# Conditioning attention, then two rotary attention and gated feed-forward layers

A Trainium2 kernel in raw Bass, and a series of changes to it. Each change is traced through the code, then its result is given.

For each sequence the kernel runs a 16-head conditioning attention and then two layers, each with normalized rotary attention and a GELU-gated feed-forward block, and it stores the rows with the residual added. The work is cut into four streams of steps (`A`, `R`, `S`, `N`), and every compute engine walks its own letter string that interleaves them, with different sequences in flight at once. The tensor engine writes PSUM banks that the streams divide among themselves; the vector and scalar engines evacuate them, Pool does side arithmetic, and SP issues the DMAs. Engines are ordered only by semaphores, whose per-sequence targets `upto` computes as the sequence number times a per-sequence count plus an offset. Setup has a conditioning part and a later `layers_setup` part, gated by `layers_loaded`, `setup_layers`, `setup_b` and `setup_done`.

## The inputs

The reference program's inputs, by name, type and shape:

~~~text
x: float32 [32, 256, 256]
fside_BxSxS_0: float32 [32, 256, 256]
itok_B_18_1004: int32 [32]
L0_cond_Wq: float32 [256, 256]
L0_cond_bq: float32 [256]
L0_cond_Wk: float32 [256, 256]
L0_cond_bk: float32 [256]
L0_cond_Wv: float32 [256, 256]
L0_cond_bv: float32 [256]
L0_cond_Wo: float32 [256, 256]
L0_cond_bo: float32 [256]
L0_cond_b_prev: float32 [1, 1, 256]
L0_cond_b_self: float32 [1, 1, 256]
L0_ffn_wqkv: float32 [2, 256, 1536]
L0_ffn_q_scale: float32 [2, 64]
L0_ffn_k_scale: float32 [2, 64]
L0_ffn_wo: float32 [2, 512, 256]
L0_ffn_ln_g: float32 [2, 256]
L0_ffn_ln_b: float32 [2, 256]
L0_ffn_w1: float32 [2, 256, 1364]
L0_ffn_b1: float32 [2, 1364]
L0_ffn_w2: float32 [2, 682, 256]
L0_ffn_b2: float32 [2, 256]
~~~

## The kernel

This version passes the check below. Parts that the changes do not touch are left out, as marked.

~~~python
from contextlib import ExitStack
import numpy as np
import concourse.bass as bass
from concourse import mybir
F32 = mybir.dt.float32
BF16 = mybir.dt.bfloat16
I32 = mybir.dt.int32
ALU = mybir.AluOpType
ACT = mybir.ActivationFunctionType
AX_X = mybir.AxisListType.X
P = 128
N = 256
D = 256
KD = D // P
TILES = N // P
CH = 16
CDH = D // CH
VW = 32
C_SCALE = 1.0 / np.sqrt(CDH)
TERMS = 6
PACK = TERMS * CDH + 1
PARTS = 3
KPACK = PACK + PARTS
CPB = 8
GROUP = P // VW
GROUPS = CH // GROUP
LAG = 8
SOFT = 4
DEPTH = 2
FH = 8
FDH = 64
INNER = FH * FDH
HP = INNER // P
HID = int(D * 4 * 2 / 3)
HFULL = HID // P
HREST = HID - HFULL * P
HK = HFULL + 1
GREST = 64
LASTW = GREST + HREST
W1T = 2 * HFULL + 1
QK_SCALE = 8.0
NEG = -1.0e30
LN_EPS = 1e-5
NORM_FLOOR = 1e-24
C_IDENT = 0
C_MASK = C_IDENT + P
C_POS = C_MASK + 3 * P
C_COS = C_POS + N
C_SIN = C_COS + TILES * 2 * FDH
C_COLS = C_SIN + TILES * 2 * FDH
ACT_TURNS = (1, 3, 5, 7)
def rotate_steps(l):
    def project(t):
        return [("qk", (l, t, c)) for c in range(2)]
    return (project(0) + [("rotate", (l, 0)), ("combine", (l, 0))] + project(1)
            + [("rotate", (l, 1))] + [("turn", (l, 0, s)) for s in range(2)]
            + [("combine", (l, 1))] + [("turn", (l, 1, s)) for s in range(2)])
def attention_steps(l):
    steps = [("value_rows", (l, t)) for t in range(TILES)] + [("scores", (l, 0)), ("scores", (l, 1))]
    for p in range(HP):
        steps += [("normalize", (l, p)), ("turn_probs", (l, 2 * p)), ("turn_probs", (l, 2 * p + 1))]
        steps += [("scores", (l, p + 2))] if p + 2 < HP else []
        steps += [("weigh", (l, p))]
    return steps + [("out_proj", (l, m)) for m in range(KD)]
def attention_banks():
    uses = []
    for name, (l, n) in attention_steps(0):
        uses += [(name, 2 * n), (name, 2 * n + 1)] if name == "scores" else [(name, n)] if name != "normalize" else []
    return uses
def feed_forward_steps(l):
    return ([("mean", (l, 0)), ("variance", (l, 0))] + [("hidden", (l, f)) for f in range(HK)]
            + [("down", (l, m)) for m in range(KD)])
def head_steps():
    steps = []
    for u in range(CH + LAG + 2):
        if u < CH:
            steps.append(("score", u))
            if u % GROUP == GROUP - 1:
                steps.append(("split", u // GROUP))
        if u % GROUP == 1 and GROUP < u < CH + GROUP:
            steps.append(("turn_max", u // GROUP - 1))
        if LAG <= u < CH + LAG:
            steps.append(("prob", u - LAG))
        if u >= LAG + GROUP and (u - LAG) % GROUP == 1:
            steps.append(("value", (u - LAG) // GROUP - 1))
    return steps
CONDITION = ([("rows", 0), ("project", 0), ("part", 1), ("project", 1), ("project", 2), ("turn_q", 0), ("part", 0),
              ("project", 3), ("project", 4), ("own_key", 0)]
             + head_steps() + [("mix", n) for n in range(3)])
ROTATE = [rotate_steps(l) for l in range(DEPTH)]
ATTEND = [attention_steps(l) for l in range(DEPTH)]
FEED = [feed_forward_steps(0), feed_forward_steps(1) + [("finish", 0)]]
CONDITIONING = {name for name, n in CONDITION}
SCRATCH = 8192
ORDER = dict(
    PE=((57, 24, 27, 1),
        "SSARASNSSASASARSARSAANARRNNSAANNAANAASAARASSSRANAAASASSSANSAASSAARSARAANARRASRNAASRASSARNARRNASSAASA"
        "ARSSSAASSRASAANNSNNNSSNSSAASSARSAASSARSRNRARSRANSA"),
    DVE=((56, 22, 27, 1),
        "SRRRRAASASSASSASAANSARNARSRARNANSSNAAAAAASANNAASSSSAAAASAARASSSSAASNRRNARRRRARNAAAASSNASASAASAAAASAS"
        "SSAASASRAANNSANNASNAARNSAARSSSSRSRSRSRSSNRNNAASNSS"),
    Activation=((56, 24, 26, 0),
        "NASASSAAARSASANSAAARNNRAAAASARSSANRAANSNNSAASAASSSRSSASASSASSAARNAARSNARAARNRAASRANARASASSAAARSASAAS"
        "RSSRARSSANANNRNNRNSNSSSSNAAASSSSNAASAARASARSSRRRAS"),
    Pool=((57, 10, 22, 0),
        "RRSSSSRRRRSSRSSRRRRNNNAARRNARANNNSSSSRANSASSSAASASSRRRRNNAAAAAAASSSSASAASSSASSSSSSSSSSSSSSSSSSSSSARR"
        "AAAAANNNRRNNAAAAAAARNNAAANNANANAAAAAAAAAAAAAAAAAAA"),
)
HEAD = dict(
    PE=(
        "AAAAAAAAAAAAAAAAAAAAAAAAAAAAAAAAAAAAAAAAAAAAAAAAAAAAAAAAAARARRAAARRSARARASAARRRRAARAAAAASAASAAAAAAAA"
        "ASAAAAAAAAAAASSAAASAAAASSSSAAASAAAASSASSSSSSASSASANARAANAARSAARRRNRARRSANARARANARAANAANARAANSAAANASA"
        "NASSSASAASAARASSSAASAAASASASSRAARRASARSSASAASRAASRASAAARASRARRASRNASA"),
    DVE=(
        "AARARAAAAAAAAAAAAAAAAASAAAAAAAAAAAAAAAAAAAAAAAAAAAAAASAAAAAAAAAARAAARARRRARRARAAAAAAAARARSAAAAAAAAAA"
        "AARAAAAASAASARASAAAAASASAAAAAASSASSSSSSSSASASAASSSASNAAAAAANRARRRRNASAAAARNNASARARRRARNAANAANAAASNAS"
        "SRSSNAAASAASSAAAASAAASSSASASAAAAASAASASAAAASRSRRAAASSSRRRRARSAASNS"),
    Activation=(
        "AAAAAAAAAAAAAAAAAAAAAAAAAAAAAAAAAAAAAAAAAAAAAAAAAAAAAAAAAARAARRRRAAAARRARRRRAAAAAARAASAASSAAAAAAAAAA"
        "AAAAAAAAAAAASASAASSAASAASSAASASAAASSSSSAASSSSASANASRAANRAAAAARSRRSRRNRRAAAAAAASANNANRRANRNANAAAASAAS"
        "ASSNSAAAAASASASAASASRAASASSSSARARASAASSSRRASAAARSAAASARARSRAARARSR"),
    Pool=(
        "RRASSAASAASASSASSSSSSSAAAASAAAAAAAAAAAAAAAAAAAAAAAAAAAAASAASAAAAARAAAAAARRRSSAAASSSSAAASSSSSSSSSASSS"
        "SSASSASSSSSSSSAARRRRRAAAAAAAAAAAAAAAAAARAAAARAAAAAAAAAAAAANNANANNRNNNNANAAAAAAAAAAAAAAAAAARRRRAAAAAR"
        "RAAAAAARRAAAAAAAAAAAAAAAAAAAAAAAAAAAAAAAAAAAAAAAA"),
)
TAIL = dict(
    PE=(
        "SSRSSSSRSRSSRSRSNSSSSSSSRSSRNSNRSRRSNRNRNSNSNSNNRSSNSRSSSRRRNSNRSNNNNSNSRSSNSSSSSNSSRSRRNRSRSNSSSSSS"
        "NSSSSSNSNNNNSSNNSSSSSSSNRNRSRRRNNRRSRNRNRRNRSNSNSSSSSSSSSNSSSSSSSSSNSSNNNNNNNNNNN"),
    DVE=(
        "ASSSSSSSRSSSSSSSSSRRRSNSSRSSRSRRNRNRRRSNNNSNSRNRNRNSSSSSSRNRSRRRSNNSNSNSNNRSSSSSRSRSNNRSSNSSNSSSSSSS"
        "RNRSSSSSNNNNSNNSSSSSSSSRRSNNSSNNRNNRRRRRNNRRNSSNRSSRSSSSSSSNSSNSSSSSSNSSSNNNNNNNNNNN"),
    Activation=(
        "ASRNSSSSSSSSRSRRRSSSSSNSSSSSRSNRSRRSRNRNRSNNNNSSNSNRSSNRRRSSSRNNSRNSNNNNNSSSSSSSNSSRSRRSSSNRRRSSSSNS"
        "SSSSSSNNNNNNSSSSNSSSSSNSSNRNRRRRNNRRRSNRRSNRNRNNNSSSSSSSSSSSSSSSNSSSSSSSSNNNNNNNNNNN"),
    Pool=(
        "RSSRSRSRSSSSSSSRSSSSRRRRRSSNNNNNRRRRRRRSSSSNRRNSRSNNSRSNRRNRRRSSNRNRSSSSRRNNSSSSSSSSNSSRRNNNSSSSSRSS"
        "SSNNRNNRRRRRRSNNSNNNNNNNNNNNSNSNSNRNSNNRRRRSSSSNSRNSSNSSSNSSSSNSSRSRSRSSSSNSNSNSSSRSSSSNNNSSSSSSSSSS"
        "S"),
)
STREAMS = dict(
    A=[(0,) + step for step in CONDITION],
    R=[(1 + l,) + step for l in range(DEPTH) for step in ROTATE[l]],
    S=[(1 + l,) + step for l in range(DEPTH) for step in ATTEND[l]],
    N=[(1 + l,) + step for l in range(DEPTH) for step in FEED[l]])
def passes_of(engine):
    cuts, letters = ORDER[engine]
    lists = {}
    for letter, cut in zip(STREAMS, cuts):
        steps = STREAMS[letter]
        lists[letter] = [(lag + 1, name, n) for lag, name, n in steps[cut:]] + steps[:cut]
    return lists, letters
def body_of(engine):
    lists, letters = passes_of(engine)
    taken = {letter: iter(steps) for letter, steps in lists.items()}
    body = [next(taken[letter]) for letter in letters]
    assert len(body) == sum(len(steps) for steps in STREAMS.values())
    return body
def edge_of(engine, passes, letters, seqs):
    lists = passes_of(engine)[0]
    taken = {letter: [(i - lag, name, n) for i in passes for lag, name, n in steps if 0 <= i - lag < seqs]
             for letter, steps in lists.items()}
    assert sorted(letters) == sorted(letter for letter, steps in taken.items() for step in steps)
    taken = {letter: iter(steps) for letter, steps in taken.items()}
    return [next(taken[letter]) for letter in letters]
LAST = dict(PE=(0, "mix", 2), DVE=(0, "mix", 1), Activation=(0, "mix", 2), Pool=(0, "split", GROUPS - 1))
LAGS = 3
PER = dict(
    rows_loaded=32, res_loaded=16, out_stored=16,
    in_turned=2, in_copied_dve=1, in_copied_act=1,
    projected=5, biased=4, query_turned=1, self_product=1, self_score=TILES, self_floor=1,
    key_high=KD, query_high=1, key_rest=KD, query_rest=1, key_mid=1, query_mid=1, key_low=1, query_low=1,
    cq_placed=16 * TERMS, ck_placed=16 * (TERMS + 1),
    c_scored=CH, c_max=CH, c_shift=GROUPS, c_split=4 * GROUPS, m_turned=GROUPS, m_copied=GROUPS, m_loaded=16 * GROUPS,
    c_turned=CH, c_probs=CH, c_pv=CH, co_copied=GROUPS, co_turned=1, self_arg=1, self_prob=1, c_mix=5,
    attn_turned=1, attn_copied=1, cond_out=1, x_start=KD,
    out_turned=1, out_ready=1,
)
PER_LAYER = dict(
    qk=TILES * 2, qk_copied=TILES * 2, squared=TILES, v_out=TILES, v_copied=TILES,
    sum_squares=TILES, floored=TILES, inv_norm=TILES, rot_cos=TILES,
    rot_sin=TILES * 2, rotated=TILES, k_scaled=TILES,
    qk_turned=TILES * 2, q_ready=TILES, k_ready=TILES,
    scored=FH, masked=FH * 2, neg_max=HP, probs=FH * 2,
    inv_sum=HP, probs_scaled=FH * 2, p_turned=FH, p_copied_act=len(ACT_TURNS), p_copied_dve=FH - len(ACT_TURNS),
    pv=FH, o_copied=HP, wo_out=KD, x_attn=KD,
    x_added=1, mean=1, centered=1, dev_squared=1, dev_added=1, variance=1, std=1,
    rstd=1, normed=1, w1_out=HK, gelu=HK, geglu=HK,
    w2_out=KD, x_ffn=KD
)
def adaln_ffn_kernel(nc, x, side, lens, wq, bq, wk, bk, wv, bv, cwo, bo, b_prev, b_self,
                     wqkv, q_scale, k_scale, wo, ln_g, ln_b, w1, b1, w2, b2, consts, out,
                     seqs):
    with ExitStack() as ctx:
        def sb(name, shape, dt=F32):
            return ctx.enter_context(nc.sbuf_tensor(name, shape, dt))
        def sem(name):
            return ctx.enter_context(nc.semaphore(name))
        cst = sb("cst", [P, C_COS])
        ident = cst[:, C_IDENT:C_IDENT + P]
# ... lines 202 to 234 left out
        def shifted(x):
            return x[:, :, :].rearrange("p k t -> p (k t)")[:, 1:1 + KD * N].rearrange("p (k t) -> p k t", k=KD)
        def by_dim(ap):
            return ap.rearrange("p (j b d) -> p b d j", j=CH // 2, b=2)
        def in_order(ap):
            return ap.rearrange("p (b d j) -> p b d j", j=CH // 2, b=2)
        class Area:
            def __init__(self, name, cols):
                self.ap, self.at, self.cols = sb(name, [P, cols]), 0, cols
            def take(self, cols):
                self.at += cols
                assert self.at <= self.cols, (self.at, self.cols)
                return self.ap[:, self.at - cols:self.at]
# ... lines 248 to 310 left out
        ps = ctx.enter_context(nc.psum_tensor("ps", [P, 8, 512], F32))
        R0, T0, N0, C0 = 0, 1, 4, 6
        S = {name: sem(name) for name in PER}
        SL = [{name: sem(f"{name}_{l}") for name in PER_LAYER} for l in range(DEPTH)]
        cond_loaded = sem("cond_loaded")
        layers_loaded = sem("layers_loaded")
        setup_pool = sem("setup_pool")
        setup_wide = sem("setup_wide")
        setup_b = sem("setup_b")
        setup_layers = sem("setup_layers")
        setup_done = sem("setup_done")
        COND_LOADS = 12
        LAYER_LOADS = 12 * DEPTH + 3
        def upto(seq, name, n):
            return seq * (PER[name] if name in PER else PER_LAYER[name]) + n
        TURNING = [(name, n) for name, n in head_steps() if name in ("score", "turn_max", "prob", "value")]
        def c_bank(name, n):
            return C0 + TURNING.index((name, n)) % 2
        BANKS = attention_banks()
        def t_bank(name, n):
            return T0 + BANKS.index((name, n)) % 3
        def previous(l, seq):
            first = isinstance(seq, int) and seq <= 1 and l == 0
            if first:
                return (0, 0) if seq == 1 else None
            if l == 0:
                return 1, seq - 2
            if isinstance(seq, int) and seq == seqs - 1:
                return 1, seq - 1
            return 0, seq + 1
        def run(eng, engine, step, layers_setup):
            body = body_of(engine)
            steps = edge_of(engine, range(LAGS), HEAD[engine], seqs)
            for i in range(LAGS, seqs):
                steps += [(i - lag, name, n) for lag, name, n in body]
            steps += edge_of(engine, range(seqs, seqs + LAGS), TAIL[engine], seqs)
            for seq, name, n in steps:
                step(seq, name, n)
                if (seq, name, n) == LAST[engine]:
                    layers_setup()
        def copy_probs(eng, copy, seq, l, h):
            if h >= 4:
                eng.wait_ge(SL[l]["pv"], upto(seq, "pv", h - 3))
            eng.wait_ge(SL[l]["p_turned"], upto(seq, "p_turned", h + 1))
            copy(pT[:, h % 4, :], ps[:, t_bank("turn_probs", h), 0:3 * P]).then_inc(
                SL[l]["p_copied_act" if h in ACT_TURNS else "p_copied_dve"], 1)
        block = ctx.enter_context(nc.Block())
        @block.sync
        def _(sp):
            def load(dst, src, loaded, column=False):
                sp.dma_start(dst, src, allow_slow_non_contiguous=column).then_inc(loaded, 16)
            def row(v, width):
                return v.rearrange("(a n) -> a n", a=1).broadcast_to([P, width])
            def load_rows(seq):
                sp.dma_start(x_rows[:, :, :], x[bass.ds(seq, 1)].rearrange(
                    "b (t p) d -> p (b t) d", p=P)).then_inc(S["rows_loaded"], 16)
                sp.dma_start(f_rows[:, :, :], side[bass.ds(seq, 1)].rearrange(
                    "b (t p) d -> p (b t) d", p=P)).then_inc(S["rows_loaded"], 16)
            def load_residual(seq):
                sp.dma_start(res_rows[:, :, :], x[bass.ds(seq, 1)].rearrange(
                    "b (t p) d -> p (b t) d", p=P)).then_inc(S["res_loaded"], 16)
# ... lines 372 to 379 left out
            load(bcol[:, 0:2], b_prev.rearrange("a b (k p) -> p (a b k)", p=P), cond_loaded, True)
            load(bcol[:, 2:4], b_self.rearrange("a b (k p) -> p (a b k)", p=P), cond_loaded, True)
            load(lens_i, lens.rearrange("(p a) -> p a", a=1), cond_loaded, True)
            load_rows(0)
            load_residual(0)
            sp.wait_ge(setup_pool, 14)
            load(turns, consts[:, C_COS:C_COLS], layers_loaded)
            for l in range(DEPTH):
                load(wqkv_s[:, l], wqkv[l].rearrange("(k p) n -> p k n", p=P), layers_loaded)
                load(wo_s[:, l], wo[l].rearrange("(k p) n -> p k n", p=P), layers_loaded)
                load(w1_s[:, l], w1[l].rearrange("(k p) n -> p k n", p=P), layers_loaded)
                load(w2_s[:, l, 0:HFULL], w2[l, 0:HFULL * P].rearrange("(k p) n -> p k n", p=P), layers_loaded)
                load(w2_s[0:HREST, l, HFULL], w2[l, HFULL * P:HID], layers_loaded)
                load(b1_raw[:, l, 0:HFULL], b1[l, HID:HID + HFULL * P].rearrange("(k p) -> p k", p=P), layers_loaded, True)
                load(b1_raw[:, l, HFULL:2 * HFULL], b1[l, 0:HFULL * P].rearrange("(k p) -> p k", p=P), layers_loaded, True)
                load(b1_raw[0:HREST, l, W1T - 1:W1T],
                     b1[l, HFULL * P:HID].rearrange("(p a) -> p a", a=1), layers_loaded, True)
                load(b1_raw[GREST:LASTW, l, W1T - 1:W1T],
                     b1[l, HID + HFULL * P:2 * HID].rearrange("(p a) -> p a", a=1), layers_loaded, True)
                load(b2_s[:, l, :], b2[l].rearrange("(k p) -> p k", p=P), layers_loaded, True)
                load(ln_gs[:, l, :], ln_g[l].rearrange("(k p) -> p k", p=P), layers_loaded, True)
                load(ln_bs[:, l, :], ln_b[l].rearrange("(k p) -> p k", p=P), layers_loaded, True)
            for s, scales in enumerate((q_scale, k_scale)):
                load(qk_sc[:, :, s, :], scales.rearrange("(a l) d -> a l d", a=1).broadcast_to([P, DEPTH, FDH]), layers_loaded)
            def place(to, placed, made, s, part, seq, terms):
                sp.wait_ge(S[made], upto(seq, made, PER[made]))
                for m in terms:
                    sp.dma_start(to[m * CDH:(m + 1) * CDH, :, :], parts[:, s, part, :]).then_inc(S[placed], 16)
            def place_parts(seq):
                if seq > 0:
                    sp.wait_ge(S["c_turned"], upto(seq, "c_turned", 0))
                sp.dma_start(cKT[PACK - 1:PACK, :, :], key_mask[seq:seq + 1, :].rearrange("p (a t) -> p a t", a=1)
                             .broadcast_to([1, CH, N])).then_inc(S["ck_placed"], 16)
                place(cKT, "ck_placed", "key_high", 1, 0, seq, (0, 1, 5))
                place(cKT, "ck_placed", "key_mid", 1, 1, seq, (2, 3))
                place(cQT, "cq_placed", "query_high", 0, 0, seq, (0, 2, 4))
                place(cKT, "ck_placed", "key_low", 1, 2, seq, (4,))
                place(cQT, "cq_placed", "query_mid", 0, 1, seq, (1, 3))
                place(cQT, "cq_placed", "query_low", 0, 2, seq, (5,))
            def load_maxima(seq):
                for g in range(GROUPS):
                    sp.wait_ge(S["m_copied"], upto(seq, "m_copied", g + 1))
                    sp.dma_start(cQT[PACK:KPACK, GROUP * g:GROUP * (g + 1), :],
                                 m_rows[0:PARTS * GROUP, g, :]).then_inc(S["m_loaded"], 16)
            def store(seq):
                sp.wait_ge(S["out_ready"], upto(seq, "out_ready", 1))
                sp.dma_start(out[bass.ds(seq, 1)].rearrange("b (t p) d -> p (b t) d", p=P),
                             res_rows[:, :, :]).then_inc(S["out_stored"], 16)
                sp.wait_ge(S["out_stored"], upto(seq, "out_stored", 16))
            def next_rows(seq):
                sp.wait_ge(S["in_turned"], upto(seq, "in_turned", 2))
                load_rows(seq + 1)
# ... lines 432 to 443 left out
        def _(pool):
# ... lines 445 to 448 left out
            for one in (X_cond, X_attn[0], X_attn[1], X_ffn):
                nc.gpsimd.memset(one[:, :, 0:1], 0.0).then_inc(setup_pool, 1)
            nc.gpsimd.memset(hid[:, HFULL, :], 0.0).then_inc(setup_pool, 1)
            nc.gpsimd.memset(w2_s[:, :, HFULL, :], 0.0).then_inc(setup_pool, 1)
            nc.gpsimd.memset(cV[:, :, :, CDH:VW], 0.0).then_inc(setup_pool, 1)
            pool.wait_ge(setup_pool, 11)
# ... lines 455 to 459 left out
            pool.wait_ge(setup_done, 1)
            def layers_setup():
                pool.wait_ge(setup_done, 2)
            def cond(seq, name, n):
                if name == "own_key":
                    pool.wait_ge(S["biased"], upto(seq, "biased", 2))
                    nc.gpsimd.tensor_tensor(prod[:, :, :], qk_c[:, :, 0:D], qk_c[:, :, D:2 * D],
                                            ALU.mult).then_inc(S["self_product"], 1)
                if name == "split":
                    g = n
                    unit = ones[:, 0:TILES * GROUP].rearrange("p (t j) -> p t j", t=TILES)
                    shift, rest_m = c_nb[:, :, GROUP * g:GROUP * (g + 1)], m_rest[:, :, GROUP * g:GROUP * (g + 1)]
                    pool.wait_ge(S["c_shift"], upto(seq, "c_shift", g + 1))
                    nc.gpsimd.tensor_tensor(m_parts[:, :, g, 0, :], shift, unit, ALU.mult).then_inc(S["c_split"], 1)
                    pool.wait_ge(S["c_split"], upto(seq, "c_split", 4 * g + 1))
                    nc.gpsimd.tensor_tensor(rest_m, shift, m_parts[:, :, g, 0, :],
                                            ALU.subtract).then_inc(S["c_split"], 1)
                    pool.wait_ge(S["c_split"], upto(seq, "c_split", 4 * g + 2))
                    nc.gpsimd.tensor_tensor(m_parts[:, :, g, 1, :], rest_m, unit, ALU.mult).then_inc(S["c_split"], 1)
                    pool.wait_ge(S["c_split"], upto(seq, "c_split", 4 * g + 3))
                    nc.gpsimd.tensor_tensor(m_parts[:, :, g, 2, :], rest_m, m_parts[:, :, g, 1, :],
# ... lines 481 to 504 left out
            def step(seq, name, n):
                (cond if name in CONDITIONING else layer)(seq, name, n)
# ... lines 507 to 510 left out
            def layers_setup():
                act.wait_ge(setup_done, 2)
# ... lines 513 to 607 left out
            def step(seq, name, n):
                (cond if name in CONDITIONING else layer)(seq, name, n)
            run(act, "Activation", step, layers_setup)
        @block.tensor
        def _(pe):
# ... lines 613 to 624 left out
            def layers_setup():
                pe.wait_ge(setup_layers, 3 * DEPTH)
                for l in range(DEPTH):
                    for c in range(W1T):
                        m = P if c < W1T - 1 else LASTW
                        for k in range(KD):
                            if c < HFULL:
                                lhs = w1_s[:, l, k, HID + c * P:HID + (c + 1) * P]
                            elif c < W1T - 1:
                                lhs = w1_s[:, l, k, (c - HFULL) * P:(c - HFULL + 1) * P]
                            else:
                                lhs = w1_last[:, l, k, :]
                            last = mm(ps[0:m, 3, l * W1T + c:l * W1T + c + 1], lhs, ln_bs[:, l, k:k + 1],
                                      start=(k == 0), stop=(k == KD - 1))
                last.then_inc(setup_b, 1)
                pe.wait_ge(setup_done, 2)
# ... lines 641 to 748 left out
            def free_bank(seq, name, n):
                at = TURNING.index((name, n))
                if at >= 2:
                    was, m = TURNING[at - 2]
                    if was == "score":
                        pe.wait_ge(S["c_max"], upto(seq, "c_max", m + 1))
                    elif was == "turn_max":
                        pe.wait_ge(S["m_copied"], upto(seq, "m_copied", m + 1))
                    elif was == "value":
                        pe.wait_ge(S["co_copied"], upto(seq, "co_copied", m + 1))
                    else:
                        pe.wait_ge(S["c_probs"], upto(seq, "c_probs", m + 1))
            def bank_free(seq, l, name, n):
                at = BANKS.index((name, n))
                if at >= 3:
                    was, m = BANKS[at - 3]
                    if was == "value_rows":
                        pe.wait_ge(SL[l]["v_copied"], upto(seq, "v_copied", m + 1))
                    elif was == "scores":
                        pe.wait_ge(SL[l]["masked"], upto(seq, "masked", 2 * m + 2))
                    elif was == "turn_probs":
                        probs_copied(seq, l, m)
                    elif was == "weigh":
                        pe.wait_ge(SL[l]["o_copied"], upto(seq, "o_copied", m + 1))
            def probs_copied(seq, l, h):
                name = "p_copied_act" if h in ACT_TURNS else "p_copied_dve"
                before = sum((g in ACT_TURNS) == (h in ACT_TURNS) for g in range(h))
                pe.wait_ge(SL[l][name], upto(seq, name, before + 1))
            def layer(seq, name, n):
# ... lines 778 to 877 left out
                elif name == "mean":
# ... lines 879 to 883 left out
                    pe.wait_ge(SL[l]["x_added"], upto(seq, "x_added", 1))
                    mm(ps[:, N0, 0:N], mean_w[:, :], xsum, start=True, stop=True).then_inc(SL[l]["mean"], 1)
                elif name == "variance":
                    pe.wait_ge(SL[l]["dev_added"], upto(seq, "dev_added", 1))
                    mm(ps[:, N0 + 1, 0:N], mean_w[:, :], hsum, start=True, stop=True).then_inc(SL[l]["variance"], 1)
                elif name == "hidden":
                    f = t
                    if f == 0:
                        pe.wait_ge(SL[l]["normed"], upto(seq, "normed", 1))
                    if f >= 2:
                        pe.wait_ge(SL[l]["geglu"], upto(seq, "geglu", f - 1))
                    if f < HFULL:
                        for c, lo in enumerate((HID + f * P, f * P)):
                            for k in range(KD):
                                last = mm(ps[:, N0 + f % 2, c * N:(c + 1) * N], w1_s[:, l, k, lo:lo + P], hn[:, k, :],
                                          start=(k == 0), stop=(k == KD - 1))
                    else:
                        for k in range(KD):
                            last = mm(ps[0:LASTW, N0 + f % 2, 0:N], w1_last[:, l, k, :], hn[:, k, :],
                                      start=(k == 0), stop=(k == KD - 1))
                    last.then_inc(SL[l]["w1_out"], 1)
                elif name == "down":
                    m = t
                    for f in range(HK):
                        if m == 0 and f in (0, HFULL):
                            pe.wait_ge(SL[l]["geglu"], upto(seq, "geglu", HFULL if f == 0 else HK))
                        last = mm(ps[:, N0 + m, 0:N], w2_s[:, l, f, m * P:(m + 1) * P],
                                  hid[:, f, :], start=(f == 0), stop=(f == HK - 1))
                    last.then_inc(SL[l]["w2_out"], 1)
            def step(seq, name, n):
                (cond if name in CONDITIONING else layer)(seq, name, n)
            run(pe, "PE", step, layers_setup)
        @block.vector
        def _(dve):
            V = nc.vector
            dve.wait_ge(setup_pool, 14)
            dve.wait_ge(cond_loaded, 16 * COND_LOADS)
            for s in range(2):
                for k in range(KD):
                    V.tensor_scalar(bwide[:, s, k, :], ones[:, :], bcol[:, 2 * s + k:2 * s + k + 1], None,
                                    ALU.mult).then_inc(setup_wide, 1)
            for i in range(2):
                for k in range(KD):
# ... lines 927 to 929 left out
            V.tensor_tensor(in_order(bias_x[:, 0:D]), in_order(ps[:, 0, 0:D]), by_dim(brow[:, D:2 * D]),
                            ALU.add).then_inc(setup_wide, 1)
            V.tensor_copy(bias_x[:, D:2 * D], brow[:, 2 * D:3 * D]).then_inc(setup_wide, 1)
            V.tensor_tensor(in_order(bias_f[:, D:2 * D]), in_order(ps[:, 1, 0:D]), by_dim(brow[:, D:2 * D]),
                            ALU.add).then_inc(setup_wide, 1)
            V.tensor_tensor(in_order(bias_f[:, 0:D]), in_order(ps[:, 2, 0:D]), by_dim(brow[:, 0:D]),
                            ALU.add).then_inc(setup_wide, 1)
            V.tensor_copy(bias_f[:, 2 * D:3 * D], brow[:, 2 * D:3 * D]).then_inc(setup_wide, 1)
            V.tensor_copy(ident_h[:, :], ident).then_inc(setup_wide, 1)
            V.tensor_copy(lens_f, lens_i).then_inc(setup_wide, 1)
            dve.wait_ge(setup_wide, 15)
            V.tensor_scalar(key_mask[:, :], pos[0:seqs, :], lens_f, NEG, ALU.is_ge, ALU.mult).then_inc(setup_wide, 1)
            dve.wait_ge(setup_b, 2)
            for b in range(KD):
                V.tensor_copy(key_bias[:, b:b + 1], ps[:, 3, b * P:b * P + 1]).then_inc(setup_wide, 1)
            dve.wait_ge(setup_wide, 18)
            V.memset(spare[:, 0, 0:1], 0.0).then_inc(setup_done, 1)
            def layers_setup():
                dve.wait_ge(layers_loaded, 16 * LAYER_LOADS)
                for l in range(DEPTH):
                    V.tensor_copy(w1_last[:, l, :, 0:HREST],
                                  w1_s[:, l, :, HFULL * P:HID]).then_inc(setup_layers, 1)
                    V.memset(w1_last[:, l, :, HREST:GREST], 0.0).then_inc(setup_layers, 1)
                    V.tensor_copy(w1_last[:, l, :, GREST:LASTW],
                                  w1_s[:, l, :, HID + HFULL * P:2 * HID]).then_inc(setup_layers, 1)
                for l in range(DEPTH):
                    for s in range(2):
                        V.tensor_tensor(
                            cos_t[:, l, :, s, :],
                            turns[:, 0:C_SIN - C_COS].rearrange("p (t s d) -> p t s d", t=TILES, s=2)[:, :, s, :],
                            qk_sc[:, l, s:s + 1, :].broadcast_to([P, TILES, FDH]),
                            ALU.mult).then_inc(setup_layers, 1)
                        for b in range(2):
                            lo, ot = b * FDH // 2, (1 - b) * FDH // 2
                            V.tensor_tensor(
                                sin_t[:, l, :, s, lo:lo + FDH // 2],
                                turns[:, C_SIN - C_COS:C_COLS - C_COS].rearrange("p (t s d) -> p t s d", t=TILES, s=2)[
                                    :, :, s, lo:lo + FDH // 2],
                                qk_sc[:, l, s:s + 1, ot:ot + FDH // 2].broadcast_to([P, TILES, FDH // 2]),
                                ALU.mult).then_inc(setup_layers, 1)
                made = 3 * DEPTH + 6 * DEPTH
                dve.wait_ge(setup_layers, made)
                dve.wait_ge(setup_b, 3)
                for l in range(DEPTH):
                    b_in = ps[:, 3, l * W1T:(l + 1) * W1T]
                    V.tensor_tensor(b1_s[:, l, 0:W1T - 1], b_in[:, 0:W1T - 1], b1_raw[:, l, 0:W1T - 1],
                                    ALU.add).then_inc(setup_layers, 1)
                    for lo, hi in ((0, HREST), (GREST, LASTW)):
                        V.tensor_tensor(b1_s[lo:hi, l, W1T - 1:W1T], b_in[lo:hi, W1T - 1:W1T],
                                        b1_raw[lo:hi, l, W1T - 1:W1T], ALU.add).then_inc(setup_layers, 1)
                    for k in range(KD):
                        V.tensor_scalar(w1_s[:, l, k, :], w1_s[:, l, k, :], ln_gs[:, l, k:k + 1], None,
                                        ALU.mult).then_inc(setup_layers, 1)
                        V.tensor_scalar(w1_last[:, l, k, :], w1_last[:, l, k, :], ln_gs[:, l, k:k + 1], None,
                                        ALU.mult).then_inc(setup_layers, 1)
                    made += 3 + 2 * KD
                dve.wait_ge(setup_layers, made)
                V.memset(spare[:, 0, 1:2], 0.0).then_inc(setup_done, 1)
            def heads(ap):
                return ap.rearrange("p (h d) -> p h d", d=CDH)
            def cond(seq, name, n):
# ... lines 991 to 994 left out
                elif name == "project":
# ... lines 996 to 999 left out
                    if n < 3:
                        V.tensor_tensor(qk_c[:, n - 1, :], bank, bias_f[:, 0:2 * D], ALU.add).then_inc(S["biased"], 1)
                    elif n == 3:
                        V.tensor_tensor(cV[:, :, :, 0:CDH], bank.rearrange("p (t h d) -> p t h d", t=TILES, d=CDH),
                                        bias_x[:, D:2 * D].rearrange("p (a h d) -> p a h d", a=1, d=CDH)
                                        .broadcast_to([P, TILES, CH, CDH]), ALU.add).then_inc(S["biased"], 1)
                    else:
                        V.tensor_tensor(cVf[:, :, :], bank.rearrange("p (t c) -> p t c", t=TILES),
                                        bias_f[:, 2 * D:3 * D].rearrange("p (a c) -> p a c", a=1)
                                        .broadcast_to([P, TILES, D]), ALU.add).then_inc(S["biased"], 1)
                elif name == "part":
                    if n == 1:
# ... lines 1012 to 1050 left out
                elif name == "mix":
                    def wide(ap):
                        return ap.rearrange("p t (h a) -> p t h a", a=1).broadcast_to([P, TILES, CH, CDH])
                    def rows(ap):
                        return ap.rearrange("p (t h d) -> p t h d", t=TILES, d=CDH)
                    if n == 0:
# ... lines 1057 to 1065 left out
                        V.tensor_tensor(rows(mix[:, 1, :]), o[:, :, :, 0:CDH], rows(mix[:, 0, :]),
                                        ALU.add).then_inc(S["c_mix"], 1)
                        dve.wait_ge(S["c_mix"], upto(seq, "c_mix", 4))
                        V.tensor_tensor(attn_c[:, :, :].rearrange("p t (h d) -> p t h d", d=CDH),
                                        rows(mix[:, 1, :]), wide(c_r[:, :, :]), ALU.mult).then_inc(S["c_mix"], 1)
                    elif n == 1:
                        dve.wait_ge(S["attn_turned"], upto(seq, "attn_turned", 1))
                        V.tensor_copy(attn_T[:, :, :], ps[:, C0, :].rearrange("p (k t) -> p k t", k=KD)
                                      ).then_inc(S["attn_copied"], 1)
            def layer(seq, name, n):
                if name == "finish":
                    dve.wait_ge(S["res_loaded"], upto(seq, "res_loaded", 16))
                    dve.wait_ge(S["out_turned"], upto(seq, "out_turned", 1))
                    V.tensor_tensor(res_rows[:, :, :], ps[:, N0, :].rearrange("p (t d) -> p t d", t=TILES),
                                    res_rows[:, :, :], ALU.add).then_inc(S["out_ready"], 1)
                    return
                l, t = n[0:2]
                if name == "rotate":
# ... lines 1084 to 1087 left out
                    V.tensor_tensor(ra.rearrange("p (s h d) -> p s h d", s=2, h=FH), qk4,
                                    cos_t[:, l, t].rearrange("p s (a d) -> p s a d", a=1)
                                    .broadcast_to([P, 2, FH, FDH]), ALU.mult).then_inc(SL[l]["rot_cos"], 1)
                    dve.wait_ge(SL[l]["squared"], upto(seq, "squared", t + 1))
                    V.tensor_reduce(ssq[:, l, t, :], rot[t].rearrange("p (h d) -> p h d", d=FDH),
                                    AX_X, ALU.add).then_inc(SL[l]["sum_squares"], 1)
                    dve.wait_ge(SL[l]["sum_squares"], upto(seq, "sum_squares", t + 1))
                    V.tensor_scalar(ssq_f[:, l, t, :], ssq[:, l, t, :], NORM_FLOOR, None,
                                    ALU.max).then_inc(SL[l]["floored"], 1)
                    for s in range(2):
                        swapped = qk4[:, s].rearrange("p h (b d) -> p h b d", b=2)[:, :, ::-1, :]
                        V.tensor_tensor(
                            rot[t][:, s * INNER:(s + 1) * INNER].rearrange("p (h b d) -> p h b d", h=FH, b=2),
                            swapped, sin_t[:, l, t, s].rearrange("p (a b d) -> p a b d", a=1, b=2)
                            .broadcast_to([P, FH, 2, FDH // 2]), ALU.mult).then_inc(SL[l]["rot_sin"], 1)
                    dve.wait_ge(SL[l]["rot_sin"], upto(seq, "rot_sin", 2 * t + 2))
                    V.tensor_tensor(rot[t], ra, rot[t], ALU.add).then_inc(SL[l]["rotated"], 1)
                elif name == "combine":
                    dve.wait_ge(SL[l]["rotated"], upto(seq, "rotated", t + 1))
                    dve.wait_ge(SL[l]["inv_norm"], upto(seq, "inv_norm", t + 1))
                    k3 = rot[t][:, INNER:2 * INNER].rearrange("p (h d) -> p h d", d=FDH)
                    V.tensor_tensor(k3, k3, inv[:, l, t, FH:2 * FH].rearrange("p (h a) -> p h a", a=1)
                                    .broadcast_to([P, FH, FDH]), ALU.mult).then_inc(SL[l]["k_scaled"], 1)
                elif name == "scores":
                    p = t
# ... lines 1113 to 1121 left out
                    V.scalar_tensor_tensor(f_nb[:, l, :, 2 * p:2 * p + 2], f_mx[:, l, :, 2 * p:2 * p + 2], -1.0,
                                           inv[:, l, :, 2 * p:2 * p + 2], op0=ALU.mult,
                                           op1=ALU.mult).then_inc(SL[l]["neg_max"], 1)
                elif name == "normalize":
                    p = t
# ... lines 1127 to 1129 left out
                    for h in (2 * p, 2 * p + 1):
                        for q in range(TILES):
                            lo, hi = (0, P) if q == 0 else (P, 3 * P)
                            V.tensor_scalar(soft[:, h % SOFT, lo:hi], soft[:, h % SOFT, lo:hi],
                                            f_inv[:, l, q, h:h + 1], None, ALU.mult).then_inc(SL[l]["probs_scaled"], 1)
                elif name == "turn_probs" and t not in ACT_TURNS:
                    copy_probs(dve, V.tensor_copy, seq, l, t)
                elif name == "out_proj":
# ... lines 1138 to 1144 left out
                    V.tensor_tensor(X_attn[l][:, m, 1:1 + N], ps[:, t_bank(name, m), 0:N], X_in[l][:, m, 1:1 + N],
                                    ALU.add).then_inc(SL[l]["x_attn"], 1)
                elif name == "mean":
                    dve.wait_ge(SL[l]["x_attn"], upto(seq, "x_attn", KD))
# ... lines 1149 to 1152 left out
                elif name == "variance":
                    dve.wait_ge(SL[l]["std"], upto(seq, "std", 1))
                    V.reciprocal(rstd_s, std_s).then_inc(SL[l]["rstd"], 1)
                    dve.wait_ge(SL[l]["rstd"], upto(seq, "rstd", 1))
                    V.tensor_tensor(hn[:, :, :], hc[:, :, :],
                                    rstd_s.rearrange("p (a t) -> p a t", a=1).broadcast_to([P, KD, N]),
                                    ALU.mult).then_inc(SL[l]["normed"], 1)
                elif name == "hidden":
                    f = t
                    rows = P if f < HFULL else HREST
                    at = N if f < HFULL else 0
                    b_at = HFULL + f
                    dve.wait_ge(SL[l]["w1_out"], upto(seq, "w1_out", f + 1))
                    dve.wait_ge(SL[l]["gelu"], upto(seq, "gelu", f + 1))
                    V.scalar_tensor_tensor(hid[0:rows, f, :], ps[0:rows, N0 + f % 2, at:at + N],
                                           b1_s[0:rows, l, b_at:b_at + 1], gate[0:rows, f % 2, :],
                                           op0=ALU.add, op1=ALU.mult).then_inc(SL[l]["geglu"], 1)
                elif name == "down":
                    m = t
                    if l == 0 and m == 0 and not (isinstance(seq, int) and seq == 0):
                        dve.wait_ge(SL[1]["x_attn"], upto(seq, "x_attn", 0))
                    dve.wait_ge(SL[l]["w2_out"], upto(seq, "w2_out", m + 1))
                    V.scalar_tensor_tensor(X_out[l][:, m, 1:1 + N], ps[:, N0 + m, 0:N],
                                           b2_s[:, l, m:m + 1], X_attn[l][:, m, 1:1 + N], op0=ALU.add,
                                           op1=ALU.add).then_inc(SL[l]["x_ffn"], 1)
            def step(seq, name, n):
                (cond if name in CONDITIONING else layer)(seq, name, n)
            run(dve, "DVE", step, layers_setup)
def constants():
# ... lines 1182 to 1198 left out
    def by_tile(a):
        return a.reshape(TILES, P, -1).transpose(1, 0, 2).reshape(P, -1)
# ... lines 1201 to 1203 left out
NAMES = ['x', 'fside_BxSxS_0', 'itok_B_18_1004', 'L0_cond_Wq', 'L0_cond_bq', 'L0_cond_Wk', 'L0_cond_bk',
# ... lines 1205 to 1207 left out
def kernel(**inputs):
# ... lines 1209 to 1212 left out
    for name in NAMES + ["constants"]:
        a = constants() if name == "constants" else np.ascontiguousarray(inputs[name])
        arrays[f"in_{name}"] = a
        args.append(nc.dram_tensor(f"in_{name}", a.shape, mybir.dt.from_np(a.dtype), kind="ExternalInput").ap())
    shape = arrays["in_x"].shape
    out = nc.dram_tensor("out", shape, F32, kind="ExternalOutput").ap()
# ... lines 1219 to 1222 left out
~~~

## The check

Each version is built for the chip and then run in the instruction-level simulator with its race detector on. The run must end, and the outputs must be finite and agree with the reference within bounds. A version can fail by a data race (a PSUM bank conflict among them), a semaphore race, a deadlock, NaN or inf, wrong values, a read of memory that it has not written, or a refusal by the build. The simulator fills memory that was never written with NaN and refuses most reads of bytes that still belong to an earlier tile.

## Change 1, to the kernel above

~~~diff
--- before.py
+++ after.py
@@ -186,7 +186,7 @@
     inv_sum=HP, probs_scaled=FH * 2, p_turned=FH, p_copied_act=len(ACT_TURNS), p_copied_dve=FH - len(ACT_TURNS),
     pv=FH, o_copied=HP, wo_out=KD, x_attn=KD,
     x_added=1, mean=1, centered=1, dev_squared=1, dev_added=1, variance=1, std=1,
-    rstd=1, normed=1, w1_out=HK, gelu=HK, geglu=HK,
+    rstd=1, normed=1, w1_out=HK, gelu=HK, geglu=HK + 1,
     w2_out=KD, x_ffn=KD
 )
 def adaln_ffn_kernel(nc, x, side, lens, wq, bq, wk, bk, wv, bv, cwo, bo, b_prev, b_self,
@@ -320,7 +320,7 @@
         setup_layers = sem("setup_layers")
         setup_done = sem("setup_done")
         COND_LOADS = 12
-        LAYER_LOADS = 12 * DEPTH + 3
+        LAYER_LOADS = 13 * DEPTH + 3
         def upto(seq, name, n):
             return seq * (PER[name] if name in PER else PER_LAYER[name]) + n
         TURNING = [(name, n) for name, n in head_steps() if name in ("score", "turn_max", "prob", "value")]
@@ -389,7 +389,8 @@
                 load(wo_s[:, l], wo[l].rearrange("(k p) n -> p k n", p=P), layers_loaded)
                 load(w1_s[:, l], w1[l].rearrange("(k p) n -> p k n", p=P), layers_loaded)
                 load(w2_s[:, l, 0:HFULL], w2[l, 0:HFULL * P].rearrange("(k p) n -> p k n", p=P), layers_loaded)
-                load(w2_s[0:HREST, l, HFULL], w2[l, HFULL * P:HID], layers_loaded)
+                for m, lo in enumerate((0, GREST)):
+                    load(w2_s[lo:lo + HREST, l, HFULL, m * P:(m + 1) * P], w2[l, HFULL * P:HID, m * P:(m + 1) * P], layers_loaded)
                 load(b1_raw[:, l, 0:HFULL], b1[l, HID:HID + HFULL * P].rearrange("(k p) -> p k", p=P), layers_loaded, True)
                 load(b1_raw[:, l, HFULL:2 * HFULL], b1[l, 0:HFULL * P].rearrange("(k p) -> p k", p=P), layers_loaded, True)
                 load(b1_raw[0:HREST, l, W1T - 1:W1T],
@@ -904,12 +905,15 @@
                     last.then_inc(SL[l]["w1_out"], 1)
                 elif name == "down":
                     m = t
-                    for f in range(HK):
-                        if m == 0 and f in (0, HFULL):
-                            pe.wait_ge(SL[l]["geglu"], upto(seq, "geglu", HFULL if f == 0 else HK))
-                        last = mm(ps[:, N0 + m, 0:N], w2_s[:, l, f, m * P:(m + 1) * P],
-                                  hid[:, f, :], start=(f == 0), stop=(f == HK - 1))
-                    last.then_inc(SL[l]["w2_out"], 1)
+                    pe.wait_ge(SL[l]["geglu"], upto(seq, "geglu", HFULL if m == 0 else HK + 1))
+                    for f in range(HFULL):
+                        mm(ps[:, N0 + m, 0:N], w2_s[:, l, f, m * P:(m + 1) * P], hid[:, f, :],
+                           start=(f == 0), stop=False)
+                    if m == KD - 1:
+                        for j in range(KD):
+                            r = GREST * j
+                            mm(ps[:, N0 + j, 0:N], w2_s[r:r + GREST, l, HFULL, j * P:(j + 1) * P],
+                               hid[r:r + GREST, HFULL, :], start=False, stop=True).then_inc(SL[l]["w2_out"], 1)
             def step(seq, name, n):
                 (cond if name in CONDITIONING else layer)(seq, name, n)
             run(pe, "PE", step, layers_setup)
@@ -1164,9 +1168,10 @@
                     b_at = HFULL + f
                     dve.wait_ge(SL[l]["w1_out"], upto(seq, "w1_out", f + 1))
                     dve.wait_ge(SL[l]["gelu"], upto(seq, "gelu", f + 1))
-                    V.scalar_tensor_tensor(hid[0:rows, f, :], ps[0:rows, N0 + f % 2, at:at + N],
-                                           b1_s[0:rows, l, b_at:b_at + 1], gate[0:rows, f % 2, :],
-                                           op0=ALU.add, op1=ALU.mult).then_inc(SL[l]["geglu"], 1)
+                    for lo in (0,) if f < HFULL else (0, GREST):
+                        V.scalar_tensor_tensor(hid[lo:lo + rows, f, :], ps[0:rows, N0 + f % 2, at:at + N],
+                                               b1_s[0:rows, l, b_at:b_at + 1], gate[0:rows, f % 2, :],
+                                               op0=ALU.add, op1=ALU.mult).then_inc(SL[l]["geglu"], 1)
                 elif name == "down":
                     m = t
                     if l == 0 and m == 0 and not (isinstance(seq, int) and seq == 0):
~~~

The last hidden chunk's second-projection weights are loaded with one output block per partition half, its `hid` rows are written to both halves, and `down` closes both accumulations with two 64-row matmuls. Two things are to be checked: whether each half of `hid[:, HFULL, :]` and `w2_s` pairs matching rows with zeros elsewhere, and whether the `geglu` waits in `down` cover every write to `hid` and every bank reuse.

Pool zeroes `hid[:, HFULL, :]` and `w2_s[:, :, HFULL, :]`, and SP waits for `setup_pool` before the layer loads. `HREST` is 42, so the two loads fill rows 0–41 of columns 0–127 and rows 64–105 of columns 128–255. The vector engine writes the same 42 products to `hid` rows 0–41 and 64–105. Matmul `j` takes 64 rows from `GREST * j` on both operands and column block `j`: 42 rows pair up, and the other 22 are zero. The loads number 1 + 26 + 2 = 29, which is `LAYER_LOADS`.

A sequence makes 5 + 2 = 7 `geglu` increments, the `HK + 1` that `upto` multiplies. `down` 0 waits for 5, so chunk 4, the last in bank 4, is consumed. `down` 1 waits for 7, so bank 5 is free and both halves are written. Its `start` clears bits of its own bank only (the Trainium skill, "PSUM — Partial Sum Buffer"), so bank 4's open sum survives. The vector engine's `down` 1 waits for the second `w2_out`, issued on the last matmul, so later `hid` writes follow every read. The first `w2_out` moves to the tensor engine's `down` 1, at letters 58 and 123 of `ORDER`; the vector engine's `down` 0 stands at letters 68 and 141, behind the vector steps that the tensor engine awaits between its `down` 0 and `down` 1, so no circle forms there.

Verdict: it passes the check.

Result: the version passed the check.

## Change 2, to the kernel above

~~~diff
--- before.py
+++ after.py
@@ -186,7 +186,7 @@
     inv_sum=HP, probs_scaled=FH * 2, p_turned=FH, p_copied_act=len(ACT_TURNS), p_copied_dve=FH - len(ACT_TURNS),
     pv=FH, o_copied=HP, wo_out=KD, x_attn=KD,
     x_added=1, mean=1, centered=1, dev_squared=1, dev_added=1, variance=1, std=1,
-    rstd=1, normed=1, w1_out=HK, gelu=HK, geglu=HK,
+    rstd=1, normed=1, w1_out=HK, gelu=HK, geglu=HK + 1,
     w2_out=KD, x_ffn=KD
 )
 def adaln_ffn_kernel(nc, x, side, lens, wq, bq, wk, bk, wv, bv, cwo, bo, b_prev, b_self,
~~~

The per-sequence count of `geglu` in `PER_LAYER` goes from `HK` to `HK + 1`, and nothing else is edited. Two things are to be checked: whether the `geglu` increments issued by the vector engine's `hidden` steps per sequence equal the count that `upto` multiplies by `seq`, and whether every `geglu` wait in the tensor engine's `hidden` and `down` can be reached for each sequence.

The vector engine's `hidden` steps run `f` from 0 to 5, and each issues one `.then_inc(SL[l]["geglu"], 1)`: 6 per sequence. `upto` now multiplies `seq` by 7. Sequence 0 has base 0 and is unaffected, but sequence 1 starts from 6 increments while its waits start from 7.

In layer 0 of sequence 1, `upto(seq, "geglu", f - 1)` at `f` = 5 is 7 + 4 = 11. That is chunk 4's increment (6 + 5), no longer chunk 3's. In `ORDER`, the tensor engine has `hidden` 5 at letter 35 and `("score", 3)` at letter 36; the vector engine has `("score", 3)` at letter 39 and `hidden` 4 at letter 44. So the tensor engine waits for the vector engine's `hidden` 4. That stands behind its `score` 3, whose scores the tensor engine issues only after `hidden` 5. With `geglu` at 10 the circle is closed.

`down` holds a second shortage, 13 asked against 12 made, but it stands later in the same tensor queue.

Verdict: it deadlocks.

Result: the version deadlocked.

~~~text
DeadlockException: Deadlock detected!
simulate(): machine quiescent with 27 timeline(s) still parked — deadlock:
  core 0 I-11702: parked on DeviceAcquire { device: Engine { engine: PE, component: WAIT_STAGE }, role: OTHER, parts: DeviceParts { mask: 65535, mode: 0 } }
  core 0 I-11702: parked on SemWait { wait: SyncWait { sync_type: semaphore, id: 182, ant_name: Some("geglu_0"), wait_mode: sem_ge_imm, wait_value: Some(11), wait_reg: None }, receive_overhead_ns: 29 }
  core 0 I-11703: parked on DeviceAcquire { device: Engine { engine: PE, component: WAIT_STAGE }, role: OTHER, parts: DeviceParts { mask: 65535, mode: 0 } }
  core 0 I-11705: parked on DeviceAcquire { device: Engine { engine: PE, component: WAIT_STAGE }, role: OTHER, parts: DeviceParts { mask: 65535, mode: 0 } }
[cut]
~~~

## Change 3, on top of change 1

~~~diff
--- before.py
+++ after.py
@@ -320,7 +320,7 @@
         setup_layers = sem("setup_layers")
         setup_done = sem("setup_done")
         COND_LOADS = 12
-        LAYER_LOADS = 13 * DEPTH + 3
+        LAYER_LOADS = 12 * DEPTH + 3
         def upto(seq, name, n):
             return seq * (PER[name] if name in PER else PER_LAYER[name]) + n
         TURNING = [(name, n) for name, n in head_steps() if name in ("score", "turn_max", "prob", "value")]
~~~

The constant `LAYER_LOADS` returns to `12 * DEPTH + 3`, while the two loads per layer for the last rows of `w2_s` remain. Two things are to be checked: whether the `layers_loaded` wait in the vector engine's `layers_setup` passes only after every transfer has landed, and whether each later read of `w2_s`, `qk_sc` and the other loaded buffers is ordered behind its own load.

In the version it starts from, SP issues one load for `turns`, thirteen per layer and two for `qk_sc`: 1 + 26 + 2 = 29 transfers, each adding 16, or 464 in all. The vector engine's `dve.wait_ge(layers_loaded, 16 * LAYER_LOADS)` now asks for 16 * 27 = 432. A transfer runs on up to 16 DMA engines that finish independently, and completion is not FIFO per issuing engine (the Trainium skill, "DMA: Bandwidth & Descriptors"). So 432 can be made up of increments from many different subsets of the 29 transfers, with 32 increments still outstanding.

The reads follow that wait directly. The vector engine copies from `w1_s`, multiplies `turns` by `qk_sc`, and later takes `b1_raw` and `ln_gs`. The tensor engine reaches `w2_s` only through `setup_done`, which is raised behind the same wait. With the value 432 naming no particular transfer, this wait orders none of these reads behind its own load.

Verdict: it fails with a semaphore race.

Result: the version failed with a semaphore race.

~~~text
SemaphoreRace: DVE (I-30100) waits for semaphore $228 layers_loaded >= 432, which can be met by SP (I-73) (incremented it to 96), SP (I-74) (incremented it to 112), SP (I-75) (incremented it to 128), SP (I-76) (incremented it to 144), SP (I-77) (incremented it to 160), SP (I-78) (incremented it to 176), SP (I-79) (incremented it to 192), SP (I-80) (incremented it to 208), SP (I-81) (incremented it to 224), SP (I-82) (incremented it to 240), SP (I-83) (incremented it to 256), SP (I-84) (incremented it to 272), SP (I-85) (incremented it to 288), SP (I-86) (incremented it to 304), SP (I-87) (incremented it to 320), SP (I-88) (incremented it to 336), SP (I-89) (incremented it to 352), SP (I-90) (incremented it to 368), SP (I-91) (incremented it to 384), SP (I-92) (incremented it to 400), SP (I-93) (incremented it to 416), SP (I-94) (incremented it to 432) and also by SP (I-75) (incremented it to 128), SP (I-76) (incremented it to 144), SP (I-77) (incremented it to 160), SP (I-78) (incremented it to 176), SP (I-79) (incremented it to 192), SP (I-80) (incremented it to 208), SP (I-81) (incremented it to 224), SP (I-82) (incremented it to 240), SP (I-83) (incremented it to 256), SP (I-84) (incremented it to 272), SP (I-85) (incremented it to 288), SP (I-86) (incremented it to 304), SP ( [cut]
~~~
